# Attention layer: an earlier place for the one-hot build, the previous unit's finish and the next mask in the Vector and Scalar streams

A Trainium2 kernel in raw Bass, reviewed for correctness before it was run.

## The reference

~~~python
import numpy as np
import jax
import jax.numpy as jnp
def _softmax(x, axis=-1):
    return jax.nn.softmax(x, axis=axis)
def _gelu(x):
    return jax.nn.gelu(x, approximate=True)
def _silu(x):
    return jax.nn.silu(x)
def _sigmoid(x):
    return jax.nn.sigmoid(x)
def _layernorm(x, axis=-1, eps=1e-05):
    m = jnp.mean(x, axis=axis, keepdims=True)
    v = jnp.var(x, axis=axis, keepdims=True)
    return (x - m) / jnp.sqrt(v + eps)
def _scatter_add(tgt, idx, src, axis=0):
    return tgt.at[idx].add(src)
def _segment_sum(src, seg, n):
    return jax.ops.segment_sum(src, seg, n)
kernel_name = 'mk_gnn_preln_d2_gnn_r8_af65fc'
def setup_inputs(seed: int=0):
    np.random.seed(seed)
    _w = jnp.asarray
    def _rec_inputs():
        import jax
        import jax.numpy as jnp
        _gk = jax.random.key(seed)
        x = -0.000202 + 1 * jax.random.normal(jax.random.fold_in(_gk, 1), (12500, 64), jnp.float32)
        _s = jax.random.randint(jax.random.fold_in(_gk, 2), (100000,), 0, 12500, jnp.int32)
        _d = jax.random.randint(jax.random.fold_in(_gk, 3), (100000,), 0, 12500, jnp.int32)
        _loop = jnp.arange(12500, dtype=jnp.int32)
        src = jnp.concatenate([_s, _d, _loop])
        dst = jnp.concatenate([_d, _s, _loop])
        _o = jnp.argsort(dst, stable=True)
        src = src[_o]
        dst = dst[_o]
        edge_attr_64 = -8.16379e-05 + 0.999858 * jax.random.normal(jax.random.fold_in(_gk, 12), (212500, 64), jnp.float32)
        return (x, src, dst, edge_attr_64)
    x, src, dst, edge_attr_64 = _rec_inputs()
    def _L0_gnn_setup():
        import jax, jax.numpy as jnp
        import numpy as np
        N_NODES = 12500
        N_EDGES = 200000
        IN_SIZE = 64
        OUT_SIZE = 64
        N_HEADS = 2
        NEG_SLOPE = 0.2
        BN_EPS = 1e-05
        key = jax.random.key(seed)
        ks = jax.random.split(key, 8)
        atom = jax.random.normal(ks[0], (N_NODES, IN_SIZE), dtype=jnp.float32)
        bond = jax.random.normal(ks[1], (N_EDGES, IN_SIZE), dtype=jnp.float32)
        W = jax.random.normal(ks[2], (IN_SIZE, OUT_SIZE * N_HEADS), dtype=jnp.float32) * 0.1
        attn_l = jax.random.normal(ks[3], (N_HEADS, OUT_SIZE), dtype=jnp.float32) * 0.1
        attn_r = jax.random.normal(ks[4], (N_HEADS, OUT_SIZE), dtype=jnp.float32) * 0.1
        bn_gamma = jnp.ones((OUT_SIZE,), dtype=jnp.float32)
        bn_beta = jnp.zeros((OUT_SIZE,), dtype=jnp.float32)
        src = jax.random.randint(ks[5], (N_EDGES,), 0, N_NODES, dtype=jnp.int32)
        dst = jax.random.randint(ks[6], (N_EDGES,), 0, N_NODES, dtype=jnp.int32)
        return {'atom': atom, 'bond': bond, 'W': W, 'attn_l': attn_l, 'attn_r': attn_r, 'bn_gamma': bn_gamma, 'bn_beta': bn_beta, 'src': src, 'dst': dst}
    _L0_gnn_all = _L0_gnn_setup()
    _L0_gnn_in = {k: v for k, v in _L0_gnn_all.items() if k in ('W', 'attn_l', 'attn_r', 'bn_gamma', 'bn_beta')}
    del _L0_gnn_all
    def _L1_gnn_setup():
        import jax, jax.numpy as jnp
        import numpy as np
        N_NODES = 6250
        N_EDGES = 100000
        D = 64
        NEG_SLOPE = 0.2
        def _gat_conv(x, src, dst, W, a_src, a_dst, b, n_nodes):
            h = x @ W
            alpha_s = h @ a_src
            alpha_d = h @ a_dst
            e = alpha_s[src] + alpha_d[dst]
            e = jnp.where(e > 0, e, NEG_SLOPE * e)
            m = jax.ops.segment_max(e, dst, num_segments=n_nodes)
            m = jnp.where(jnp.isfinite(m), m, 0.0)
            ex = jnp.exp(e - m[dst])
            s = jax.ops.segment_sum(ex, dst, num_segments=n_nodes)
            alpha = ex / (s[dst] + 1e-16)
            out = jax.ops.segment_sum(alpha[:, None] * h[src], dst, num_segments=n_nodes)
            return out + b
        def _add_self_loops(edge_index, n_nodes):
            loop = jnp.arange(n_nodes, dtype=edge_index.dtype)
            src = jnp.concatenate([edge_index[0], loop])
            dst = jnp.concatenate([edge_index[1], loop])
            return (src, dst)
        key = jax.random.key(seed)
        ks = jax.random.split(key, 16)
        x = jax.random.normal(ks[0], (N_NODES, D), dtype=jnp.float32)
        edge_index = jax.random.randint(ks[1], (2, N_EDGES), 0, N_NODES, dtype=jnp.int32)
        sc = 1.0 / np.sqrt(D)
        def lin(k):
            return jax.random.uniform(k, (D, D), jnp.float32, -sc, sc)
        def att(k):
            return jax.random.uniform(k, (D,), jnp.float32, -sc, sc)
        return {'x': x, 'edge_index': edge_index, 'W1': lin(ks[2]), 'a1s': att(ks[3]), 'a1d': att(ks[4]), 'b1': jnp.zeros((D,), jnp.float32), 'W2': lin(ks[5]), 'a2s': att(ks[6]), 'a2d': att(ks[7]), 'b2': jnp.zeros((D,), jnp.float32), 'W3': lin(ks[8]), 'a3s': att(ks[9]), 'a3d': att(ks[10]), 'b3': jnp.zeros((D,), jnp.float32)}
    _L1_gnn_all = _L1_gnn_setup()
    _L1_gnn_in = {k: v for k, v in _L1_gnn_all.items() if k in ('W1', 'a1s', 'a1d', 'b1', 'W2', 'a2s', 'a2d', 'b2', 'W3', 'a3s', 'a3d', 'b3')}
    del _L1_gnn_all
    return {'x': x, 'src': src, 'dst': dst, 'edge_attr_64': edge_attr_64, 'L0_gnn_W': _L0_gnn_in['W'], 'L0_gnn_attn_l': _L0_gnn_in['attn_l'], 'L0_gnn_attn_r': _L0_gnn_in['attn_r'], 'L0_gnn_bn_gamma': _L0_gnn_in['bn_gamma'], 'L0_gnn_bn_beta': _L0_gnn_in['bn_beta'], 'L1_gnn_W1': _L1_gnn_in['W1'], 'L1_gnn_a1s': _L1_gnn_in['a1s'], 'L1_gnn_a1d': _L1_gnn_in['a1d'], 'L1_gnn_b1': _L1_gnn_in['b1'], 'L1_gnn_W2': _L1_gnn_in['W2'], 'L1_gnn_a2s': _L1_gnn_in['a2s'], 'L1_gnn_a2d': _L1_gnn_in['a2d'], 'L1_gnn_b2': _L1_gnn_in['b2'], 'L1_gnn_W3': _L1_gnn_in['W3'], 'L1_gnn_a3s': _L1_gnn_in['a3s'], 'L1_gnn_a3d': _L1_gnn_in['a3d'], 'L1_gnn_b3': _L1_gnn_in['b3']}
def reference(x, src, dst, edge_attr_64, L0_gnn_W, L0_gnn_attn_l, L0_gnn_attn_r, L0_gnn_bn_gamma, L0_gnn_bn_beta, L1_gnn_W1, L1_gnn_a1s, L1_gnn_a1d, L1_gnn_b1, L1_gnn_W2, L1_gnn_a2s, L1_gnn_a2d, L1_gnn_b2, L1_gnn_W3, L1_gnn_a3s, L1_gnn_a3d, L1_gnn_b3):
    import jax
    import jax.numpy as jnp
    def _L0_gnn_ref(atom, bond, W, attn_l, attn_r, bn_gamma, bn_beta, src, dst):
        import jax, jax.numpy as jnp
        import numpy as np
        N_NODES = 12500
        N_EDGES = 200000
        IN_SIZE = 64
        OUT_SIZE = 64
        N_HEADS = 2
        NEG_SLOPE = 0.2
        BN_EPS = 1e-05
        N = atom.shape[0]
        H, D = attn_l.shape
        h_edge = ((atom[src] + bond) @ W).reshape(-1, H, D)
        h_node = (atom @ W).reshape(-1, H, D)
        el = jnp.einsum('ehd,hd->eh', h_edge, attn_l)
        er = jnp.einsum('nhd,hd->nh', h_node, attn_r)
        s = el + er[dst]
        s = jnp.where(s > 0, s, NEG_SLOPE * s)
        smax = jax.ops.segment_max(s, dst, num_segments=N)
        ex = jnp.exp(s - smax[dst])
        denom = jax.ops.segment_sum(ex, dst, num_segments=N)
        alpha = ex / denom[dst]
        ft = jax.ops.segment_sum(h_edge * alpha[..., None], dst, num_segments=N)
        h = ft.mean(axis=1)
        mu = h.mean(axis=0)
        var = h.var(axis=0)
        h = (h - mu) / jnp.sqrt(var + BN_EPS) * bn_gamma + bn_beta
        h = jax.nn.relu(h)
        return h
    def _L1_gnn_ref(x, edge_index, W1, a1s, a1d, b1, W2, a2s, a2d, b2, W3, a3s, a3d, b3):
        import jax, jax.numpy as jnp
        import numpy as np
        N_NODES = 6250
        N_EDGES = 100000
        D = 64
        NEG_SLOPE = 0.2
        def _gat_conv(x, src, dst, W, a_src, a_dst, b, n_nodes):
            h = x @ W
            alpha_s = h @ a_src
            alpha_d = h @ a_dst
            e = alpha_s[src] + alpha_d[dst]
            e = jnp.where(e > 0, e, NEG_SLOPE * e)
            m = jax.ops.segment_max(e, dst, num_segments=n_nodes)
            m = jnp.where(jnp.isfinite(m), m, 0.0)
            ex = jnp.exp(e - m[dst])
            s = jax.ops.segment_sum(ex, dst, num_segments=n_nodes)
            alpha = ex / (s[dst] + 1e-16)
            out = jax.ops.segment_sum(alpha[:, None] * h[src], dst, num_segments=n_nodes)
            return out + b
        def _add_self_loops(edge_index, n_nodes):
            loop = jnp.arange(n_nodes, dtype=edge_index.dtype)
            src = jnp.concatenate([edge_index[0], loop])
            dst = jnp.concatenate([edge_index[1], loop])
            return (src, dst)
        n = x.shape[0]
        src, dst = _add_self_loops(edge_index, n)
        h = _gat_conv(x, src, dst, W1, a1s, a1d, b1, n)
        h = jax.nn.relu(h)
        h = _gat_conv(h, src, dst, W2, a2s, a2d, b2, n)
        h = jax.nn.relu(h)
        return _gat_conv(h, src, dst, W3, a3s, a3d, b3, n)
    edge_index = jnp.stack([src, dst])
    h = jnp.maximum(_layernorm(x, axis=-1), 0.0)
    x = x + _L0_gnn_ref(h, edge_attr_64, L0_gnn_W, L0_gnn_attn_l, L0_gnn_attn_r, L0_gnn_bn_gamma, L0_gnn_bn_beta, src, dst)
    h = jnp.maximum(_layernorm(x, axis=-1), 0.0)
    x = x + _L1_gnn_ref(h, edge_index, L1_gnn_W1, L1_gnn_a1s, L1_gnn_a1d, L1_gnn_b1, L1_gnn_W2, L1_gnn_a2s, L1_gnn_a2d, L1_gnn_b2, L1_gnn_W3, L1_gnn_a3s, L1_gnn_a3d, L1_gnn_b3)
    return x
_drawn_inputs = setup_inputs
def setup_inputs(seed=0):
    import zlib
    import numpy as np
    out = dict(_drawn_inputs(seed))
    spreads = {'L0_gnn_bn_gamma': (1.0, 0.2),
     'L0_gnn_bn_beta': (0.0, 0.1),
     'L1_gnn_b1': (0.0, 0.8),
     'L1_gnn_b2': (0.0, 0.281),
     'L1_gnn_b3': (0.0, 0.1)}
    factors = {'L1_gnn_a1s': 8.0,
     'L1_gnn_a1d': 64.0,
     'L1_gnn_W2': 3.038,
     'L1_gnn_a2s': 63.779,
     'L1_gnn_a2d': 59.845,
     'L1_gnn_a3s': 64.0,
     'L1_gnn_a3d': 64.0}
    for name, (base, spread) in spreads.items():
        noise = np.random.default_rng([zlib.crc32(name.encode()), seed]).standard_normal(out[name].shape)
        drawn = base * np.exp(spread * noise) if base else spread * noise
        out[name] = jnp.asarray(drawn.astype(out[name].dtype))
    for name, factor in factors.items():
        out[name] = (out[name] * factor).astype(out[name].dtype)
    return out
~~~

## The kernel before

This version passed the check below.

Parts that the change does not touch are left out, as marked.

~~~python
from contextlib import ExitStack
import concourse.bass as bass
from concourse import mybir
F32 = mybir.dt.float32
I32 = mybir.dt.int32
BF16 = mybir.dt.bfloat16
ALU = mybir.AluOpType
ACT = mybir.ActivationFunctionType
AX = mybir.AxisListType
P = 128
D = 64
NB = 125
Q = 18
CAP = P * Q
GROUP = 4
BANK = 512
CHUNKS = -(-Q // GROUP)
SLOPE = 0.2
EPS = 1e-5
BIG = float(2 ** 80)
ROW = D + 2
def bcast(ap, axis, count):
# ... lines 23 to 28 left out
class Constants:
    def __init__(self, nc, ctx):
        def sb(name, shape, dt=F32):
            return ctx.enter_context(nc.sbuf_tensor(name, shape, dt))
# ... lines 33 to 39 left out
    def sem(self, name):
        self.taken.append(self.nc.alloc_semaphore(name=name))
# ... lines 42 to 46 left out
def wait_apart(eng, sem, value, passed):
    eng.wait_ge(sem, value)
    eng.sem_inc(passed, 1)
def own_steps(eng, chain, base=0):
    count = {}
# ... lines 52 to 58 left out
def list_units(nc, con, dst, unit_ints, unit_floats, n_nodes, n_edges):
# ... lines 60 to 65 left out
    with ExitStack() as ctx:
        def sb(name, shape, dt=F32):
            return ctx.enter_context(nc.sbuf_tensor(name, shape, dt))
        def ps(name):
            return ctx.enter_context(nc.psum_tensor(name, [P, BANK], F32))
# ... lines 71 to 113 left out
        MADE = 13
# ... lines 115 to 273 left out
def first_nodes(nc, con, x, attn_l, attn_r, w, table, heads, n_nodes):
    nb = n_nodes // NB
    with ExitStack() as ctx:
        def sb(name, shape, dt=F32):
            return ctx.enter_context(nc.sbuf_tensor(name, shape, dt))
        def ps(name):
            return ctx.enter_context(nc.psum_tensor(name, [P, BANK], F32))
# ... lines 281 to 336 left out
def middle_nodes(nc, con, x, h0, gamma, beta, w, a_src, a_dst, x_mid, table, n_nodes):
    nb = n_nodes // NB
    with ExitStack() as ctx:
        def sb(name, shape, dt=F32):
            return ctx.enter_context(nc.sbuf_tensor(name, shape, dt))
        def ps(name):
            return ctx.enter_context(nc.psum_tensor(name, [P, BANK], F32))
# ... lines 344 to 413 left out
def attention_layer(nc, con, name, units, src, dst, table, out, edge_attr=None, attn_l=None, w_out=None,
                    bias=None, residual=None, next_weights=None):
    unit_ints, unit_floats = units
    first = edge_attr is not None
    heads = 2 if first else 1
    row = D + 2 * heads
    part = D + 1
    vals = 2 * heads
    out_cols = D if (first or residual is not None) else ROW
    OUT_LAG = 3 if residual is None else 2
    PARTS = 3
    SCORE_AT = BANK // 2
    PROJ_AT = P
    MAX_AT = BANK // 2
    with ExitStack() as ctx:
        def sb(tag, shape, dt=F32):
            return ctx.enter_context(nc.sbuf_tensor(f"{name}_{tag}", shape, dt))
        def ps(tag):
            return ctx.enter_context(nc.psum_tensor(f"{name}_{tag}", [P, BANK], F32))
# ... lines 433 to 453 left out
        max_state = sb("max_state", [NB, heads])
        rescale = two(sb, "rescale", [NB, heads])
        node_vals = sb("node_vals", [NB, vals])
        rest = sb("rest", [NB, vals])
# ... lines 458 to 465 left out
        result_t = sb("result_t", [heads * D, NB])
        if first:
            edges = two(sb, "edges", [P, Q, D])
            pairs_t = sb("pairs_t", [P, Q // 2, P])
# ... lines 470 to 476 left out
        else:
            bias_sb = sb("bias_sb", [NB, D])
            self_row = sb("self_row", [NB, part])
            self_max = sb("self_max", [NB, 1])
            if residual is not None:
                res_sb = two(sb, "res_sb", [NB, D])
            else:
# ... lines 484 to 489 left out
        rows_taken = two(sem, "rows_taken")
        store_int_loaded, w_loaded, w_made, state_set = (
            sem("store_int_loaded"), sem("w_loaded"), sem("w_made"), sem("state_set"))
        chain = sem("chain")
        passed_sp, passed_gp, passed_te = sem("passed_sp"), sem("passed_gp"), sem("passed_te")
# ... lines 495 to 498 left out
        masked_made, columns_maxed, maxima_turned = (
            sem("masked_made"), sem("columns_maxed"), sem("maxima_turned"))
        split_made, expanded, logits_made, weights_made = (
            sem("split_made"), sem("expanded"), sem("logits_made"), sem("weights_made"))
        rows_weighted, aggregated = sem("rows_weighted"), sem("aggregated")
        result_made, result_turned, result_copied, projected, out_made = (
            sem("result_made"), sem("result_turned"), sem("result_copied"), sem("projected"), sem("out_made"))
# ... lines 506 to 510 left out
        with nc.Block() as block:
            @block.sync
            def _(sp):
# ... lines 514 to 518 left out
                    return array[bass.ds(edge0, CAP)].rearrange("(p t) -> p t", p=P)
                def wait_used(sem, value, wait):
                    if wait:
                        wait_apart(sp, sem, value, passed_sp)
                def load_unit(u, h, k, wait):
                    sp.dma_start(unit_int[h][:, :], unit_ints[bass.ds(u, 1), :]).then_inc(int_loaded[h], 16)
                    wait_apart(sp, int_loaded[h], 16 * k + 16, passed_sp)
                    node0 = node0_of(unit_int[h])
                    edge0 = sp.value_load(unit_int[h][0:1, 1:2], min_val=0, max_val=src.shape[0] - CAP)
                    wait_used(gathered[h], 16 * Q * k, wait)
                    sp.dma_start(idx[h][:, :], window(src, edge0)).then_inc(idx_loaded[h], 16)
                    wait_used(onehot_built, 2 * k + h - 1, wait)
                    sp.dma_start(dst_ids[h][:, :], window(dst, edge0)).then_inc(meta_loaded[h], 16)
                    wait_used(rows_weighted, 2 * k + h - 1, wait)
                    sp.dma_start(unit_par[h][:, :], unit_floats[bass.ds(u, 1), :].to_broadcast([P, 4])
                                 ).then_inc(meta_loaded[h], 16)
                    if first:
                        sp.dma_start(edges[h][:, :, :], edge_attr[bass.ds(edge0, CAP), :]
                                     .rearrange("(p t) d -> p t d", p=P)).then_inc(edges_loaded[h], 16)
                    sp.dma_start(own[h][:, :], table[bass.ds(node0, NB), :]).then_inc(own_loaded[h], 16)
                def load_residual(n, h):
                    if residual is not None:
                        node0 = node0_of(unit_int[h])
                        if not (isinstance(n, int) and n == 0):
                            wait_apart(sp, out_made, n, passed_sp)
                        sp.dma_start(res_sb[h][:, :], residual[bass.ds(node0, NB), :]
                                     ).then_inc(res_loaded[h], 16)
                def store(u, h, k):
                    sp.dma_start(store_int[:, :], unit_ints[bass.ds(u, 1), :]).then_inc(store_int_loaded, 16)
                    wait_apart(sp, store_int_loaded, 16 * u + 16, passed_sp)
                    node0 = node0_of(store_int)
                    wait_apart(sp, stored[1 - h], 16 * k + 32 + 16 * h, passed_sp)
                    wait_apart(sp, out_made, u + OUT_LAG, passed_sp)
                    sp.dma_start(out[bass.ds(node0, NB), :], out_sb[h][:, :]).then_inc(stored[h], 16)
                if first:
                    for half in range(2):
                        sp.dma_start(w_cols[half * D:(half + 1) * D, :], w_out).then_inc(w_loaded, 16)
                        sp.dma_start(w_heads[half * D:(half + 1) * D, :], w_out[:, half * D:(half + 1) * D]
                                     ).then_inc(w_loaded, 16)
                    sp.dma_start(al[:, :], attn_l.rearrange("h d -> (h d)").partition_broadcast(P)
                                 ).then_inc(w_loaded, 16)
                else:
                    sp.dma_start(bias_sb[:, :], bias.partition_broadcast(NB)).then_inc(w_loaded, 16)
                    if next_weights:
                        load_extended(sp, ext, *next_weights, w_loaded)
                for h in range(2):
                    sp.sem_inc(stored[h], 32)
                sp.sem_inc(res_loaded[1], 16)
                load_unit(0, 0, 0, False)
                load_unit(1, 1, 0, False)
                for h in range(2):
                    load_residual(h, h)
                    load_unit(2 + h, h, 1, True)
                with sp.Fori(0, last) as i:
                    for h in range(2):
                        n = sp.snap(2 * i + 2 + h)
                        load_residual(n, h)
                        load_unit(n + 2, h, i + 2, True)
                        store(sp.snap(2 * i + h), h, i)
                for h in range(2):
                    store(sp.snap(2 * last + h), h, last)
                for h in range(2):
                    wait_apart(sp, idx_loaded[h], 16 * pairs + 16, passed_sp)
                    wait_apart(sp, meta_loaded[h], 32 * pairs + 32, passed_sp)
                    wait_apart(sp, own_loaded[h], 16 * pairs + 16, passed_sp)
                    if first:
                        wait_apart(sp, edges_loaded[h], 16 * pairs + 16, passed_sp)
                    wait_apart(sp, stored[h], 16 * pairs + 32, passed_sp)
            @block.gpsimd
            def _(gp):
                pairs = unit_pairs(gp)
                with gp.Fori(0, pairs) as i:
                    for h in range(2):
                        gp.wait_ge(rows_taken[h], i + 1)
                        wait_apart(gp, idx_loaded[h], 16 * i + 16, passed_gp)
                        for t in range(Q):
                            gp.indirect_dma_start(rows_in[h][:, t, :], None, table[:, :],
                                                  bass.IndirectOffsetOnAxis(ap=idx[h][:, t:t + 1], axis=0)
                                                  ).then_inc(gathered[h], 16)
            @block.vector
            def _(ve):
                pairs = unit_pairs(ve)
                STEPS = 20 if first else 23
                ve.wait_ge(w_loaded, 5 * 16 if first else 4 * 16 if next_weights else 16)
                if first:
                    step = own_steps(ve, w_made)
                    step(ve.tensor_tensor(al[:, :], al[:, :], w_cols[:, :], ALU.mult))
                    step(ve.tensor_reduce(wl[:, :], al[:, :].rearrange("p (h d) -> p h d", h=heads), AX.X,
                                          ALU.add))
                    step(ve.memset(pair_w[:, :], 0.0))
                    step(ve.tensor_copy(pair_w[0:D, 0:heads], wl[0:D, :]))
                    step(ve.tensor_copy(pair_w[D:P, heads:2 * heads], wl[D:P, :]))
                elif next_weights:
                    make_extended(ve, own_steps(ve, w_made), ext)
                step = own_steps(ve, state_set)
                step(ve.memset(acc[:, :], 0.0))
                step(ve.memset(rescale[1][:, :], 0.0))
                step(ve.memset(max_state[:, :], 0.0))
                step(ve.memset(ps_acc[0:NB, 0:heads * part], 0.0))
                if residual is not None:
                    step(ve.memset(res_sb[1][:, :], 0.0))
                step(ve.memset(ps_out[:, :], 0.0))
                ve.sem_inc(result_turned, 1)
                def build_onehot(n, k, h):
                    ve.wait_ge(meta_loaded[h], 32 * k + 32)
                    ve.tensor_scalar(dst_local[:, :], dst_ids[h][:, :], unit_par[h][:, 0:1], None,
                                     ALU.subtract).then_inc(local_made, 1)
                    ve.wait_ge(local_made, n + 1)
                    ve.tensor_tensor(onehot[h][:, :, :], bcast(con.iota_nodes[:, :], 1, Q),
                                     bcast(dst_local[:, :], 2, NB), ALU.is_equal).then_inc(onehot_built, 1)
                def finish(i, h, n, step):
                    ve.wait_ge(weights_made, 2 * n + 2)
                    for hd in range(heads):
                        span = slice(hd * part, (hd + 1) * part)
                        step(ve.scalar_tensor_tensor(acc[:, span], acc[:, span], rescale[1 - h][:, hd:hd + 1],
                                                     ps_acc[0:NB, span], ALU.mult, ALU.add))
                    step(ve.tensor_scalar(inverse[:, :], acc[:, D::part], 1e-16, None, ALU.add))
                    step(ve.reciprocal(inverse[:, :], inverse[:, :]))
                    if first:
                        step(ve.tensor_scalar(result[:, 0:D], acc[:, 0:D], inverse[:, 0:1], None, ALU.mult))
                        ve.tensor_scalar(result[:, D:2 * D], acc[:, part:part + D], inverse[:, 1:2], None,
                                         ALU.mult).then_inc(result_made, 1)
                        return
                    ve.scalar_tensor_tensor(result[:, :], acc[:, 0:D], inverse[:, 0:1], bias_sb[:, :],
                                            ALU.mult, ALU.add).then_inc(result_made, 1)
                    if residual is not None:
                        ve.wait_ge(result_made, n + 1)
                        ve.wait_ge(res_loaded[1 - h], 16 * i + 16)
                        ve.wait_ge(stored[1 - h], 16 * i + 16 + 16 * h)
                        ve.tensor_tensor(out_sb[1 - h][:, :], result[:, :], res_sb[1 - h][:, :], ALU.add
                                         ).then_inc(out_made, 1)
                def begin(h, step):
                    carries, begins, low = (unit_par[h][0:NB, k:k + 1] for k in (1, 2, 3))
                    step(ve.tensor_copy(node_vals[:, 0:heads], own[h][:, D + heads:row]))
                    if first:
                        step(ve.tensor_scalar(max_before[:, :], max_state[:, :], carries, low, ALU.mult, ALU.add))
                        return
                    step(ve.tensor_tensor(self_max[:, :], own[h][:, D:D + 1], own[h][:, D + 1:D + 2], ALU.add))
                    step(ve.scalar_tensor_tensor(self_max[:, :], self_max[:, :], SLOPE, self_max[:, :],
                                                 ALU.mult, ALU.max))
                    step(ve.tensor_scalar(self_max[:, :], self_max[:, :], begins, None, ALU.mult))
                    step(ve.scalar_tensor_tensor(max_before[:, :], max_state[:, :], carries, self_max[:, :],
                                                 ALU.mult, ALU.add))
                def begin_sums(h, step):
                    carries, begins = (unit_par[h][0:NB, k:k + 1] for k in (1, 2))
                    ve.tensor_scalar(self_row[:, 0:D], own[h][:, 0:D], begins, None, ALU.mult)
                    step(ve.tensor_copy(self_row[:, D:part], begins))
                    step(ve.scalar_tensor_tensor(acc[:, :], acc[:, :], carries, self_row[:, :],
                                                 ALU.mult, ALU.add))
                def weigh(i, h, n, k_next, step):
                    ve.wait_ge(gathered[h], 16 * Q * i + 16 * Q)
                    ve.wait_ge(own_loaded[h], 16 * i + 16)
                    if first:
                        ve.wait_ge(scores_copied, n + 1)
                        ve.wait_ge(edges_loaded[h], 16 * i + 16)
                        ve.tensor_tensor(scores_sum[:, :, :], edge_scores[:, :, :], rows_in[h][:, :, D:D + heads],
                                         ALU.add).then_inc(scores_ready, 1)
                        ve.tensor_tensor(edges[h][:, :, :], edges[h][:, :, :], rows_in[h][:, :, 0:D], ALU.add
                                         ).then_inc(rows_taken[h], 1)
                    begin(h, step)
                    for hd in range(heads):
                        ve.wait_ge(masked_made, heads * n + hd + 1)
                        ve.tensor_reduce(column_max[:, hd, :], masked[:, hd, :, :].rearrange("p t n -> p n t"),
                                         AX.X, ALU.max).then_inc(columns_maxed, 1)
                    ve.wait_ge(maxima_turned, n + 1)
                    step(ve.tensor_reduce(max_src[:, :], ps_acc[0:NB, MAX_AT:MAX_AT + heads * P]
                                          .rearrange("p (h e) -> p h e", h=heads), AX.X, ALU.max))
                    step(ve.tensor_tensor(max_unit[:, :], node_vals[:, 0:heads], max_src[:, :], ALU.add))
                    step(ve.scalar_tensor_tensor(max_unit[:, :], max_unit[:, :], SLOPE, max_unit[:, :],
                                                 ALU.mult, ALU.max))
                    step(ve.tensor_tensor(node_vals[:, heads:vals], max_before[:, :], max_unit[:, :], ALU.max))
                    step(ve.tensor_copy(node_split[:, 0, :], node_vals[:, :]))
                    step(ve.tensor_tensor(rest[:, :], node_vals[:, :], node_split[:, 0, :], ALU.subtract))
                    step(ve.tensor_copy(node_split[:, 1, :], rest[:, :]))
                    ve.tensor_tensor(node_split[:, 2, :], rest[:, :], node_split[:, 1, :], ALU.subtract
                                     ).then_inc(split_made, 1)
                    step(ve.tensor_tensor(rescale[h][:, :], max_before[:, :], node_vals[:, heads:vals],
                                          ALU.subtract))
                    step(ve.tensor_copy(max_state[:, :], node_vals[:, heads:vals]))
                    ve.wait_ge(expanded, n + 1)
                    step(ve.tensor_reduce(edge_vals[:, :, :], ps_edge[:, 0:Q * PARTS * vals]
                                          .rearrange("p (t s k) -> p t k s", s=PARTS, k=vals), AX.X, ALU.add))
                    scores = scores_sum[:, :, :] if first else rows_in[h][:, :, D:D + 1]
                    step(ve.tensor_tensor(logits[:, :, :], scores, edge_vals[:, :, 0:heads], ALU.add))
                    step(ve.scalar_tensor_tensor(logits[:, :, :], logits[:, :, :], SLOPE, logits[:, :, :],
                                                 ALU.mult, ALU.max))
                    step(ve.tensor_tensor(logits[:, :, :], logits[:, :, :], edge_vals[:, :, heads:vals],
                                          ALU.subtract))
                    ve.tensor_scalar(logits[:, :, :], logits[:, :, :], 0.0, None, ALU.min).then_inc(logits_made, 1)
                    ve.wait_ge(aggregated, n + 1)
                    build_onehot(n + 1, k_next, 1 - h)
                    finish(i, h, n, step)
                    if not first:
                        begin_sums(h, step)
                    ve.wait_ge(weights_made, 2 * n + 3)
                    rows = edges[h] if first else rows_in[h]
                    for hd in range(heads):
                        ins = ve.tensor_tensor(weighted[:, :, hd * part:hd * part + D], rows[:, :, 0:D],
                                               bcast(weights[:, :, hd], 2, D), ALU.mult)
                    if not first:
                        ins.then_inc(rows_taken[h], 1)
                    ve.tensor_copy(weighted[:, :, D::part], weights[:, :, :]).then_inc(rows_weighted, 1)
                for h in range(2):
                    ve.sem_inc(rows_taken[h], 1)
                build_onehot(0, 0, 0)
                with ve.Fori(0, pairs) as i:
                    for h in range(2):
                        n = ve.snap(2 * i + h)
                        step = own_steps(ve, chain, ve.snap(n * STEPS))
                        weigh(i, h, n, i + h, step)
                        assert step.taken() == STEPS, step.taken()
                n = ve.snap(2 * pairs)
                ve.wait_ge(aggregated, n + 1)
                finish(pairs, 0, n, own_steps(ve, chain, ve.snap(n * STEPS)))
            @block.scalar
            def _(ac):
                pairs = unit_pairs(ac)
                def copy_pairs(n):
                    ac.wait_ge(pairs_turned, n + 1)
                    for j0 in range(0, Q // 2, GROUP):
                        j1 = min(j0 + GROUP, Q // 2)
                        ins = ac.activation(
                            pairs_t[:, j0:j1, :],
                            ps_big[j0 // GROUP][:, 0:(j1 - j0) * P].rearrange("p (j e) -> p j e", e=P),
                            ACT.Copy)
                    ins.then_inc(pairs_copied, 1)
                def copy_scores(n):
                    ac.wait_ge(scored, n + 1)
                    ac.activation(edge_scores[:, :, :], ps_out[:, SCORE_AT:SCORE_AT + Q * heads]
                                  .rearrange("p (t k) -> p t k", k=heads), ACT.Copy
                                  ).then_inc(scores_copied, 1)
                def make_mask(n, h):
                    ac.wait_ge(onehot_built, n + 1)
                    ac.activation(mask[:, :, :], onehot[h][:, :, :], ACT.Copy, bias=-BIG, scale=BIG
                                  ).then_inc(mask_made, 1)
                def copy_result(n):
                    if residual is None:
                        ac.wait_ge(result_turned, n + 1)
                        ac.activation(result_t[:, :], ps_out[0:heads * D, 0:NB], ACT.Copy if first else ACT.Relu
                                      ).then_inc(result_copied, 1)
                def copy_out(i, h, n):
                    if residual is None:
                        ac.wait_ge(projected, n + 1)
                        ac.wait_ge(stored[h], 16 * i + 16)
                        ac.activation(out_sb[h][:, :], ps_out[0:NB, PROJ_AT:PROJ_AT + out_cols], ACT.Copy,
                                      scale=1.0 / heads).then_inc(out_made, 1)
                ac.sem_inc(weights_made, 2)
                if first:
                    copy_pairs(0)
                    copy_scores(0)
                make_mask(0, 0)
                with ac.Fori(0, pairs) as i:
                    for h in range(2):
                        n = ac.snap(2 * i + h)
                        ac.wait_ge(mask_made, n + 1)
                        if first:
                            ac.wait_ge(scores_ready, n + 1)
                        else:
                            ac.wait_ge(gathered[h], 16 * Q * i + 16 * Q)
                        for hd in range(heads):
                            for t in range(Q):
                                score = scores_sum[:, t, hd:hd + 1] if first else rows_in[h][:, t, D:D + 1]
                                ins = ac.activation(masked[:, hd, t, :], mask[:, t, :], ACT.Identity, bias=score)
                            ins.then_inc(masked_made, 1)
                        ac.wait_ge(turned, n + 1)
                        for g in range(CHUNKS):
                            cols = len(chunk_cols(g)) * P
                            ins = ac.activation(onehot_t[:, g * BANK:g * BANK + cols], ps_big[g][0:NB, 0:cols],
                                                ACT.Copy)
                        ins.then_inc(onehot_copied, 1)
                        copy_result(n)
                        if first:
                            copy_pairs(n + 1)
                        ac.wait_ge(logits_made, n + 1)
                        ac.activation(weights[:, :, :], logits[:, :, :], ACT.Exp).then_inc(weights_made, 1)
                        ac.activation(rescale[h][:, :], rescale[h][:, :], ACT.Exp).then_inc(weights_made, 1)
                        if first:
                            ac.wait_ge(scored, n + 2)
                        copy_out(i, h, n)
                        if first:
                            copy_scores(n + 1)
                        make_mask(n + 1, 1 - h)
                for h in range(2):
                    n = ac.snap(2 * pairs + h)
                    copy_result(n)
                    copy_out(pairs, h, n)
            @block.tensor
            def _(te):
                pairs = unit_pairs(te)
                def turn_pairs(n, k, h):
                    te.wait_ge(edges_loaded[h], 16 * k + 16)
                    for j in range(Q // 2):
                        ins = te.transpose(ps_big[j // GROUP][:, j % GROUP * P:(j % GROUP + 1) * P],
                                           edges[h][:, 2 * j:2 * j + 2, :].rearrange("p t d -> p (t d)"),
                                           con.ident[:, :])
                    ins.then_inc(pairs_turned, 1)
                def score_pairs(n):
                    te.wait_ge(pairs_copied, n + 1)
                    for j in range(Q // 2):
                        at = SCORE_AT + 2 * heads * j
                        ins = te.matmul(ps_out[:, at:at + 2 * heads], pairs_t[:, j, :], pair_w[:, :])
                    ins.then_inc(scored, 1)
                def turn_onehot(n, h):
                    te.wait_ge(onehot_built, n + 1)
                    for t in range(Q):
                        ins = te.transpose(ps_big[t // GROUP][0:NB, t % GROUP * P:(t % GROUP + 1) * P],
                                           onehot[h][:, t, :], con.ident[:, :])
                    ins.then_inc(turned, 1)
                def project(n):
                    if residual is None:
                        te.wait_ge(result_copied, n + 1)
                        te.matmul(ps_out[0:NB, PROJ_AT:PROJ_AT + out_cols], result_t[:, :],
                                  w_heads[:, :] if first else ext[0][:, :]).then_inc(projected, 1)
                def turn_result(n):
                    if residual is None:
                        te.wait_ge(out_made, n + 1)
                        wait_apart(te, result_made, n + 1, passed_te)
                        te.transpose(ps_out[0:heads * D, 0:NB], result[:, :], con.ident[0:NB, 0:NB]
                                     ).then_inc(result_turned, 1)
                te.sem_inc(aggregated, 1)
                te.wait_ge(result_turned, 1)
                if first:
                    te.wait_ge(w_made, 5)
                    turn_pairs(0, 0, 0)
                    score_pairs(0)
                elif next_weights:
                    te.wait_ge(w_made, 4)
                turn_onehot(0, 0)
                with te.Fori(0, pairs) as i:
                    for h in range(2):
                        n = te.snap(2 * i + h)
                        te.wait_ge(columns_maxed, heads * n + heads)
                        for hd in range(heads):
                            ins = te.transpose(ps_acc[0:NB, MAX_AT + hd * P:MAX_AT + (hd + 1) * P],
                                               column_max[:, hd, :], con.ident[:, :])
                        ins.then_inc(maxima_turned, 1)
                        te.wait_ge(onehot_copied, n + 1)
                        if first:
                            turn_pairs(n + 1, i + h, 1 - h)
                        te.wait_ge(split_made, n + 1)
                        for t in range(Q):
                            ins = te.matmul(ps_edge[:, PARTS * vals * t:PARTS * vals * (t + 1)],
                                            onehot_t[:, t * P:(t + 1) * P],
                                            node_split[:, :, :].rearrange("p s k -> p (s k)"))
                        ins.then_inc(expanded, 1)
                        project(n)
                        if first:
                            score_pairs(n + 1)
                        turn_onehot(n + 1, 1 - h)
                        if first:
                            te.wait_ge(scores_copied, n + 2)
                        turn_result(n)
                        te.wait_ge(rows_weighted, n + 1)
                        for t in range(Q):
                            ins = te.matmul(ps_acc[0:NB, 0:heads * part], onehot[h][:, t, :], weighted[:, t, :],
                                            start=t == 0, stop=t == Q - 1)
                        ins.then_inc(aggregated, 1)
                n = te.snap(2 * pairs)
                project(n)
                turn_result(n)
                project(te.snap(n + 1))
def graph_network(nc, n_nodes, n_edges, x, src, dst, edge_attr, w0, attn_l, attn_r, gamma, beta, w1, a1s,
                  a1d, b1, w2, a2s, a2d, b2, w3, a3s, a3d, b3, out):
    blocks = n_nodes // NB
    rounds = -(-n_edges // CAP)
    grid = -(-(blocks * rounds + 2) // P) * P
    def dram(name, shape, dt=F32):
        return nc.dram_tensor(name, shape, dt).ap()
    unit_ints, unit_floats = dram("unit_ints", (grid, 2), I32), dram("unit_floats", (grid, 4))
    h_in = dram("h_in", (n_nodes, D + 4))
    h_heads, x_mid = dram("h_heads", (n_nodes, D)), dram("x_mid", (n_nodes, D))
    tables = [dram(f"table{k}", (n_nodes, ROW)) for k in range(3)]
    units = unit_ints, unit_floats
    with ExitStack() as ctx:
        con = Constants(nc, ctx)
        list_units(nc, con, dst, unit_ints, unit_floats, n_nodes, n_edges)
        con.end_phase()
        first_nodes(nc, con, x, attn_l, attn_r, w0, h_in, 2, n_nodes)
        con.end_phase()
        attention_layer(nc, con, "heads", units, src, dst, h_in, h_heads,
                        edge_attr=edge_attr, attn_l=attn_l, w_out=w0)
        con.end_phase()
        middle_nodes(nc, con, x, h_heads, gamma, beta, w1, a1s, a1d, x_mid, tables[0], n_nodes)
        plain = [(b1, (w2, a2s, a2d)), (b2, (w3, a3s, a3d)), (b3, None)]
        for k, (bias, following) in enumerate(plain):
            con.end_phase()
            attention_layer(nc, con, f"plain{k}", units, src, dst, tables[k],
                            tables[k + 1] if following else out, bias=bias, next_weights=following,
                            residual=None if following else x_mid)
NAMES = ["x", "src", "dst", "edge_attr_64", "L0_gnn_W", "L0_gnn_attn_l", "L0_gnn_attn_r", "L0_gnn_bn_gamma",
         "L0_gnn_bn_beta", "L1_gnn_W1", "L1_gnn_a1s", "L1_gnn_a1d", "L1_gnn_b1", "L1_gnn_W2", "L1_gnn_a2s",
         "L1_gnn_a2d", "L1_gnn_b2", "L1_gnn_W3", "L1_gnn_a3s", "L1_gnn_a3d", "L1_gnn_b3"]
def kernel(**inputs):
    import numpy as np
    import concourse.bacc as bacc
    from concourse.bass_utils import run_bass_kernel_spmd
    arrays = {name: np.ascontiguousarray(inputs[name]) for name in NAMES}
    n_nodes, n_edges = arrays["x"].shape[0], arrays["src"].shape[0]
    for name, fill in (("src", 0), ("dst", 2 * n_nodes), ("edge_attr_64", 0)):
        a = arrays[name]
        arrays[name] = np.concatenate([a, np.full((CAP,) + a.shape[1:], fill, a.dtype)])
    nc = bacc.Bacc("TRN2", target_bir_lowering=False, num_devices=1)
    args = [nc.dram_tensor("in_" + name, arrays[name].shape, mybir.dt.from_np(arrays[name].dtype),
                           kind="ExternalInput").ap() for name in NAMES]
    out = nc.dram_tensor("out", (n_nodes, D), F32, kind="ExternalOutput").ap()
    graph_network(nc, n_nodes, n_edges, *args, out)
    r = run_bass_kernel_spmd(nc, [{"in_" + name: arrays[name] for name in NAMES}], core_ids=[0])
    return r.results[0]["out"]
~~~

## The change

The change shortens the serial part of each attention trip. Vector builds the next unit's one-hot, finishes the previous unit and starts the new sums while Scalar is still making the masked scores, instead of after the logits. Scalar makes the next mask before it waits for the logits, so the following trip finds it ready. The initial `rescale[1]` now goes through the same Exp as every later one, and that Exp supplies one of the two starting counts of `weights_made`.

~~~diff
--- before.py
+++ after.py
@@ -675,8 +675,13 @@
                                          ALU.add).then_inc(scores_ready, 1)
                         ve.tensor_tensor(edges[h][:, :, :], edges[h][:, :, :], rows_in[h][:, :, 0:D], ALU.add
                                          ).then_inc(rows_taken[h], 1)
                     begin(h, step)
+                    ve.wait_ge(aggregated, n + 1)
+                    build_onehot(n + 1, k_next, 1 - h)
+                    finish(i, h, n, step)
+                    if not first:
+                        begin_sums(h, step)
                     for hd in range(heads):
                         ve.wait_ge(masked_made, heads * n + hd + 1)
                         ve.tensor_reduce(column_max[:, hd, :], masked[:, hd, :, :].rearrange("p t n -> p n t"),
                                          AX.X, ALU.max).then_inc(columns_maxed, 1)
@@ -704,13 +709,8 @@
                                                  ALU.mult, ALU.max))
                     step(ve.tensor_tensor(logits[:, :, :], logits[:, :, :], edge_vals[:, :, heads:vals],
                                           ALU.subtract))
                     ve.tensor_scalar(logits[:, :, :], logits[:, :, :], 0.0, None, ALU.min).then_inc(logits_made, 1)
-                    ve.wait_ge(aggregated, n + 1)
-                    build_onehot(n + 1, k_next, 1 - h)
-                    finish(i, h, n, step)
-                    if not first:
-                        begin_sums(h, step)
                     ve.wait_ge(weights_made, 2 * n + 3)
                     rows = edges[h] if first else rows_in[h]
                     for hd in range(heads):
                         ins = ve.tensor_tensor(weighted[:, :, hd * part:hd * part + D], rows[:, :, 0:D],
@@ -761,9 +761,11 @@
                         ac.wait_ge(projected, n + 1)
                         ac.wait_ge(stored[h], 16 * i + 16)
                         ac.activation(out_sb[h][:, :], ps_out[0:NB, PROJ_AT:PROJ_AT + out_cols], ACT.Copy,
                                       scale=1.0 / heads).then_inc(out_made, 1)
-                ac.sem_inc(weights_made, 2)
+                ac.sem_inc(weights_made, 1)
+                ac.wait_ge(state_set, 2)
+                ac.activation(rescale[1][:, :], rescale[1][:, :], ACT.Exp).then_inc(weights_made, 1)
                 if first:
                     copy_pairs(0)
                     copy_scores(0)
                 make_mask(0, 0)
@@ -788,17 +790,17 @@
                         ins.then_inc(onehot_copied, 1)
                         copy_result(n)
                         if first:
                             copy_pairs(n + 1)
+                        make_mask(n + 1, 1 - h)
                         ac.wait_ge(logits_made, n + 1)
                         ac.activation(weights[:, :, :], logits[:, :, :], ACT.Exp).then_inc(weights_made, 1)
                         ac.activation(rescale[h][:, :], rescale[h][:, :], ACT.Exp).then_inc(weights_made, 1)
                         if first:
                             ac.wait_ge(scored, n + 2)
                         copy_out(i, h, n)
                         if first:
                             copy_scores(n + 1)
-                        make_mask(n + 1, 1 - h)
                 for h in range(2):
                     n = ac.snap(2 * pairs + h)
                     copy_result(n)
                     copy_out(pairs, h, n)
~~~

## The check

The check is the build for the chip, then a run in the instruction-level simulator with its race detector on. The run must end, and the outputs must be finite and agree with the reference within bounds. The ways it can end:

A. it passes
B. a data race: two accesses to the same memory (SBUF, PSUM or DRAM) that nothing orders, a PSUM bank conflict among them
C. a semaphore race: a wait that different increments can meet, or an increment or clear that is not ordered with a wait and can change what the wait sees
D. deadlock or hang: instructions wait on each other for ever, whether the build finds the cycle, the simulator stops, or the run times out
E. NaN or inf turns up in an output or on the way
F. wrong values: finite, but they differ from the reference by more than the check allows
G. a read of memory that was never written or still holds another tile's data, or an access out of bounds
H. the build refuses the kernel: no space, an operand or instruction that the hardware rules do not allow, or a check of the builder such as low-precision accumulation
I. the chip stops the program with an error

## The review, before the run

Unit n uses half h. Trip n finishes unit n-1 and builds the one-hot of unit n+1.

**Deadlock.**
- Scalar's moved `make_mask(n + 1, 1 - h)` needs `onehot_built` at n+2. Vector now issues that build before `ve.wait_ge(masked_made, ...)`, so the two do not wait on each other.
- Before the build, Vector needs `aggregated` n+1, which comes from Tensor's trip n-1. It also needs `meta_loaded[1-h]` for unit n+1. That load waits for `rows_weighted` ≥ n, which trip n-1 provides. The store ahead of it, store(n-4), needs at most `out_made` n-1.
- In the first layer Scalar's `copy_pairs(n + 1)` waits for `pairs_turned` n+2. Tensor gives it after `columns_maxed`, which Vector reaches without the new mask.
- In the residual layer, `finish` waits for store(n-3). That store follows load_unit(n+1) and needs `out_made` n-1, both satisfied by trip n-1. The residual of unit n-1 is loaded earlier still.
- Start and end also close: `finish(0)` sees `res_loaded[1]` 16 and `stored[1]` 32. The last build uses unit 2·pairs, which is loaded.

**`weights_made`.** It starts at 1 (`sem_inc`) + 1 (Exp) = 2, and each trip adds 2. `finish(n)` waits for 2n+2, the rescale Exp of trip n-1. The weighting waits for 2n+3. No count shifts.

**`rescale[1]`.** Scalar waits for `state_set` 2, which is the memset's step. Vector reads it only after `weights_made` 2. Exp(0)=1 multiplies a zero `acc`, so the value is harmless.

**`ps_acc`.** `finish` reads columns 0 to heads·65 after `aggregated` n+1. The next Tensor write to that bank is the maxima transpose, which waits for `columns_maxed`. Vector raises that after the stepped reads. The PSUM page of the Trainium skill forbids two engines in one bank and quadrant at once; here they alternate. The first read finds the memset zeros.

**`onehot[1-h]`.** Its old readers are aggregation n-1 and `turn_onehot(n-1)`, both covered by `aggregated` n+1. The third, `make_mask(n-1)`, is covered by the `masked_made` wait of trip n-1.

**`result`.** `turn_result(n-1)` precedes aggregation n-1 on Tensor, so the same wait protects the earlier overwrite.

**`ps_big`, `ps_out`, `ps_edge`.** Tensor's order is unchanged. `onehot_copied`, `pairs_copied`, `out_made`, `scores_copied` and `split_made` still guard each reuse.

**`masked`.** Scalar still passes `logits_made` n+1 before overwriting it, and Vector's reductions are done by then.

**Loads.** `dst_ids[h]` for unit u waits for `onehot_built` ≥ u-1. `unit_par`, `own` and `edges` wait for `rows_weighted` ≥ u-1. An earlier one-hot releases only `dst_ids`, whose reader has finished.

**Arithmetic and step counts.** `finish` and `begin_sums` write `acc`, `inverse`, `result`, `self_row` and, in the residual layer, `out_sb[1-h]`, and nothing between the old and new places uses those. `rescale[1-h]` is not rewritten before the read. The number of steps is still 20 or 23, so the assertion holds.

**Least trusted place: `mask` in the plain layers.** `mask` has one buffer. Trip n's Identity activations read it, and `make_mask(n+1)` then writes it on the same engine.
- Formerly `logits_made` stood between the two.
- In the first layer the order still follows through `pairs_turned`, `columns_maxed` and `masked_made`.
- In the plain layers `turned`, `result_turned` and `onehot_built` do not depend on those reads, so only Scalar's program order remains, with five PSUM copies between.
- This is write-after-read on one engine. The Trainium skill's TensorE page calls the ScalarE queue strict FIFO. The same-engine hazard measured on the VectorE page is read-after-write, and here that case is covered by `ac.wait_ge(mask_made, n + 1)`.
- A detector that wants a semaphore even for write-after-read would report it. Otherwise it is safe.

Chances: A 0.77, B 0.13, C 0.03, D 0.03, E 0.01, F 0.01, G 0.01, H 0.01, I 0.00.

Forecast: A

## The result

The version failed with a data race.

~~~text
RaceCondition: Single-core race (core 0)
WRITE(plain0_mask) without proper synchronization with prior op READ(plain0_mask) which is Activation instruction #5121, but this WRITE is only synchronized with Activation instructions through #5120.
Prior Instruction I-3669 : ACT Activation wait:S[plain0_gathered0]>=R[Activation_tmp_3666] out=[dt.float32@plain0_masked_set:[[2250, 128], [1, 125]]] in=[dt.bfloat16@plain0_mask_set:[[2250, 128], [1, 125]], dt.float32@plain0_rows_in0_set+64:[[1188, 128], [1, 1]], 1, 0] func=ActivationFunctionType.Identity 
Current Instruction I-3698 : ACT Activation wait:S[plain0_onehot_built]>=R[Activation_tmp_3695] out=[dt.bfloat16@plain0_mask_set:[[2250, 128], [1, 2250]]] in=[dt.float32@plain0_onehot1_set:[[2250, 128], [1, 2250]], -1208925819614629200000000, 1208925819614629200000000, 0] func=ActivationFunctionType.Copy  update:S[plain0_mask_made]++1
~~~

## The repair

A later version passed the same check. Against the failing version:

~~~diff
--- before.py
+++ after.py
@@ -785,18 +785,19 @@
                         ac.wait_ge(turned, n + 1)
                         for g in range(CHUNKS):
                             cols = len(chunk_cols(g)) * P
                             ins = ac.activation(onehot_t[:, g * BANK:g * BANK + cols], ps_big[g][0:NB, 0:cols],
                                                 ACT.Copy)
                         ins.then_inc(onehot_copied, 1)
                         copy_result(n)
                         if first:
                             copy_pairs(n + 1)
+                        ac.wait_ge(masked_made, heads * n + heads)
                         make_mask(n + 1, 1 - h)
                         ac.wait_ge(logits_made, n + 1)
                         ac.activation(weights[:, :, :], logits[:, :, :], ACT.Exp).then_inc(weights_made, 1)
                         ac.activation(rescale[h][:, :], rescale[h][:, :], ACT.Exp).then_inc(weights_made, 1)
                         if first:
                             ac.wait_ge(scored, n + 2)
                         copy_out(i, h, n)
                         if first:
                             copy_scores(n + 1)
~~~

## Why

**The fault.** `mask` has a single buffer. In each half-trip Scalar reads it in 18 Identity activations per head (18 in a plain layer) and later writes it for the next unit. The change moved the write:

- Before: `ac.wait_ge(logits_made, n + 1)` stood ahead of `make_mask(n + 1, 1 - h)`. Vector raises `logits_made` only after `ve.wait_ge(masked_made, heads * n + hd + 1)`, so that wait proved the mask reads were complete.
- After: `make_mask(n + 1, 1 - h)` comes right after the `onehot_copied` copies, `copy_result(n)` and, in the first layer only, `copy_pairs(n + 1)`.

**What is left in the plain layers.** Three waits lie between the reads and the write (two in the residual layer, where `copy_result` is empty). None depends on this unit's mask reads.

- `turned` n+1 comes from `turn_onehot` of unit n, which Tensor issued in the previous half-trip, or before the loop for unit 0.
- `result_turned` n+1 comes from `turn_result(n-1)`, or for n = 0 from Vector's starting increment.
- `onehot_built` n+2 now comes from a build that Vector issues before it waits for this unit's `masked_made`.

**Reading the message.**

- The prior read takes its bias at `plain0_rows_in0_set+64`. A row has 66 columns, so offset 64 is t = 0, column D. It is the first of the 18 Identities, and it carries the `gathered0` wait.
- The write reads `plain0_onehot1_set`, so it is `make_mask(n + 1, 1)` in the h = 0 half.
- The detector sees Scalar's own instructions ordered through #5120 and the read is #5121, so knowledge stops just before the first Identity. That fits the code. For n = 0, the wait on `mask_made` covers `make_mask(0, 0)`, the instruction just before. For later n, `result_turned` reaches back through `out_made` n to the previous `copy_out`, again the instruction just before.

**Why the first layer did not trip.** It runs earlier, and the report names `plain0`. There `copy_pairs(n + 1)` waits for `pairs_turned` n+2. Tensor issues those transposes after its waits for `columns_maxed` and `onehot_copied` of unit n, and `columns_maxed` follows the mask reads through `masked_made`.

**The repair.** One line is added: `ac.wait_ge(masked_made, heads * n + heads)` before the moved `make_mask`.

- Each head's last Identity raises `masked_made` once, so unit n brings it to heads·(n+1). In a plain layer that is n+1.
- The wait covers the last of the 18 reads, not only the one reported.
- Scalar raises the semaphore itself in instructions already issued, so no cycle can arise.
- It is a real completion wait on the racing accesses, so it cures the race and does not merely silence the check. In the first layer it is redundant.

The earlier `build_onehot`, `finish` and `begin_sums`, and the starting Exp with the changed `weights_made` count, stay as they were in the version that passed. They are not faults. For this fault the earlier one-hot matters because it makes `onehot_built` independent of the mask reads.

**Not settled.** The wait values sit in registers, so the report does not name the trip; by the code, the first half-trip is already exposed. The failing run stopped in `plain0`, so the other plain layers were not reached in it. By the code the residual layer has the same gap, with `copy_result` empty there.

## On a chip

Harm on a chip looks unlikely: the Trainium skill's TensorE page calls ScalarE's queue strict FIFO, and its ScalarE page measures back-to-back activations overlapping by only about 93 ns, while at least five PSUM copies stand between the mask reads and the write. This is an inference from those pages and the code (not run on a chip), and neither page states that a later write can never overtake an earlier read.

## The review in hindsight

The review named the cause exactly but chose another letter. It found that in the plain layers `turned`, `result_turned` and `onehot_built` "do not depend on those reads, so only Scalar's program order remains". That is what the detector reported.

The step that went wrong is the conclusion: "This is write-after-read on one engine", followed by "Otherwise it is safe". It judged whether the chip would go wrong, and took it as likelier that the check accepts queue order as ordering, although it said that a detector that wants a semaphore even for write-after-read would report the place. The check is a race detector, and nothing in the code showed that it exempts Scalar's own accesses.

The code gave a hint the other way. `build_onehot` has Vector wait for its own `local_made`, and Scalar waits for its own `mask_made`, so issue order was not relied on there, though both of those waits guard a read after a write. In the passing version `logits_made` stood between exactly these reads and this write, and the change moved the write ahead of that wait without a replacement.

A small slip: it counted five PSUM copies in between for the plain layers. Where `residual is None` there are six, with `copy_result`. Its tracing of the first layer, the counts and the other buffers agrees with the repaired version's pass.

## What to carry to other kernels

When an instruction moves ahead of a wait, list every hazard that the wait covered, including hazards between two instructions of the same engine. For a single-buffered tile that compute instructions read, find a semaphore path or an explicit drain between every earlier read and the next write. Here the race detector did not count Scalar's program order as such a path. Check whether an increment already sits on the last read: in this kernel one did, and a wait on it by the same engine closed the gap and kept the new order.
